# A change to a kernel

A Trainium2 kernel in raw Bass for eight cores. Each change is traced through the code before it is run; then its result is given, and at the end why.

## The inputs

From the reference program:

~~~python
kernel_name = 'mk_seq_preln_d1_jaxref_2048_6dfbfe'
def setup_inputs(seed: int = 0):
    np.random.seed(seed)
    _w = jnp.asarray
    def _L0_attn_setup():
        import jax, jax.numpy as jnp
        import numpy as np
        IN_FEATURES = 2048
        HEAD_NUM = 64
        D = IN_FEATURES // HEAD_NUM
        SCALE = float(np.sqrt(D))
        key = jax.random.key(seed)
        ks = jax.random.split(key, 9)
        F = IN_FEATURES
        x = jax.random.normal(ks[0], (4, 1024, F), dtype=jnp.float32)
        w = lambda k: jax.random.normal(k, (F, F), dtype=jnp.float32) * 0.02
        b = lambda k: jax.random.normal(k, (F,), dtype=jnp.float32) * 0.01
        return {'x': x, 'Wq': w(ks[1]), 'bq': b(ks[2]), 'Wk': w(ks[3]), 'bk': b(ks[4]), 'Wv': w(ks[5]), 'bv': b(ks[6]), 'Wo': w(ks[7]), 'bo': b(ks[8])}
    _L0_attn_in = _L0_attn_setup()
    def _L0_ffn_setup():
        import jax, jax.numpy as jnp
        import numpy as np
        DIM = 2048
        HID = 5632
        ZERO_POINT = 128.0
        def _qlinear(x, wq, scale):
            W = (wq.astype(jnp.float32) - ZERO_POINT) * scale[:, None]
            return jnp.einsum('bsd,hd->bsh', x, W)
        key = jax.random.key(seed)
        ks = jax.random.split(key, 7)
        B, S = (4, 2048)
        sg = jax.random.uniform(ks[1], (HID,)) * (0.02 / np.sqrt(DIM)) + 0.0001
        su = jax.random.uniform(ks[3], (HID,)) * (0.02 / np.sqrt(DIM)) + 0.0001
        sd = jax.random.uniform(ks[5], (DIM,)) * (0.02 / np.sqrt(HID)) + 0.0001
        return {'x': jax.random.normal(ks[0], (B, S, DIM), dtype=jnp.float32), 'wq_gate': jax.random.randint(ks[2], (HID, DIM), 0, 256, dtype=jnp.int32), 's_gate': sg, 'wq_up': jax.random.randint(ks[4], (HID, DIM), 0, 256, dtype=jnp.int32), 's_up': su, 'wq_down': jax.random.randint(ks[6], (DIM, HID), 0, 256, dtype=jnp.int32), 's_down': sd}
    _L0_ffn_in = _L0_ffn_setup()
    _d = {
        "L0_attn_x": _L0_attn_in["x"],
        "L0_attn_Wq": _L0_attn_in["Wq"],
        "L0_attn_bq": _L0_attn_in["bq"],
        "L0_attn_Wk": _L0_attn_in["Wk"],
        "L0_attn_bk": _L0_attn_in["bk"],
        "L0_attn_Wv": _L0_attn_in["Wv"],
        "L0_attn_bv": _L0_attn_in["bv"],
        "L0_attn_Wo": _L0_attn_in["Wo"],
        "L0_attn_bo": _L0_attn_in["bo"],
        "L0_ffn_wq_gate": _L0_ffn_in["wq_gate"],
        "L0_ffn_s_gate": _L0_ffn_in["s_gate"],
        "L0_ffn_wq_up": _L0_ffn_in["wq_up"],
        "L0_ffn_s_up": _L0_ffn_in["s_up"],
        "L0_ffn_wq_down": _L0_ffn_in["wq_down"],
        "L0_ffn_s_down": _L0_ffn_in["s_down"],
    }
    _x0 = _d["L0_attn_x"]
    _d["L0_attn_x"] = jax.random.normal(jax.random.fold_in(jax.random.key(seed), 1), (2, 4096, 2048), dtype=_x0.dtype)
    del _x0
    return _d
~~~

## The kernel

This version passes the check below. Parts that the changes do not touch are left out, as marked.

~~~python
import math
import numpy as np
import concourse.bass as bass
import concourse.mybir as mybir
from concourse.bass_utils import run_bass_kernel_spmd
F32 = mybir.dt.float32
BF16 = mybir.dt.bfloat16
I32 = mybir.dt.int32
AF = mybir.ActivationFunctionType
ALU = mybir.AluOpType
AX = mybir.AxisListType
D = 2048
HID = 5632
NH = 32
NP = 16
TB = 4096
TO = 1024
INVS = 1.0 / math.sqrt(32.0)
EPS = 1e-5
NHC = 44
GRP = 8
NB = 32 * NP
VISIT = (0, 3, 6, 9, 12)
GAPS = [x for x in range(32) if x % 16 not in VISIT]
LATE = 64
def later(p):
    return [(p, "q", 0, ()), (p, "q", 1, ())] + [(p, "k", i, ()) for i in range(8)] + \
           [(p, "v", i, ()) for i in (0, 4, 1, 5, 2, 6, 3, 7)]
PARTS = [
# ... lines 30 to 38 left out
STREAM = [(1, "k", 7, ()), (1, "q", 0, ()), (1, "q", 1, ())]
STREAM += [(1, "v", i, ()) for i in (0, 4, 1, 5, 2, 6, 3, 7)]
STREAM += [g for p in range(2, NP) for g in later(p)]
MAIN = [g for part in PARTS for g in part] + STREAM
VORD = [[i for (p, w, i, _) in MAIN if (p, w) == (x, "v")] for x in range(NP)]
RND = ["QAB", "ABQ"] + ["QAB"] * (NP - 2)
ROUND_AT = {6: (1, "A"), 12: (1, "B"), 19: (1, "Q")}
T_AT = {21: 1}
for _p in range(2, NP):
    ROUND_AT.update({32 * (_p - 1) + _x: (_p, _r) for _x, _r in ((16, "Q"), (25, "A"), (28, "B"))})
    T_AT[32 * (_p - 1) + 30] = _p
SQUARES = {13: (0, (0, 2)), 14: (0, (1, 3)), 24: (1, (0, 2)), 28: (1, (1, 3))}
EVAC = {"q": 4, "k": 2, "v": 1, "n": 1, "t": 1}
HEADN = sum(len(part) for part in PARTS)
FIRST, PER = 16 * 11 - LATE, 16 * 18
def target(b):
    w, k = b // 32, len([x for x in GAPS if x <= b % 32])
    if w == 0:
        return (FIRST * k + 21) // 22
    if w == NP - 1:
        return FIRST + (w - 1) * PER + min(LATE, 8 * k)
    return FIRST + (w - 1) * PER + (PER * k + 21) // 22
def rounds(order):
    return sum(len(sides) for (_, _, _, sides) in order)
def quota(tt):
    if tt < 4:
        return 0
    g = tt // 4 - 1
    count = [16 * len(o) + rounds(o) for o in PARTS]
    return sum(count[:g]) + (count[g] * (tt % 4 + 1) + 3) // 4
GR, BANK, PREV, last = [], [], [], {4: None, 5: None, 6: None, 7: None}
ENDS0, ENDS = [[] for _ in range(33)], [[] for _ in range(NB)]
def ended(group, bank, slot):
    PREV.append(last[bank])
    last[bank] = len(GR)
    GR.append(group)
    BANK.append(bank)
    slot.append(group)
_done = _tt = 0
for _m, (_p, _w, _i, _sides) in enumerate([g for o in PARTS for g in o]):
    for _step in range(16):
        for _r in [_r for (_s, _r) in _sides if _s == _step] + [None]:
            _done += 1
            while _tt < 32 and quota(_tt) < _done:
                _tt += 1
            if _r is not None:
                ended((_p, "t", 0) if _r == "t" else (_p, "n", _r), 4 + (_m + 2) % 4, ENDS0[_tt])
    ended((_p, _w, _i), 4 + _m % 4, ENDS0[_tt])
HEADG = len(GR)
_done = 0
for _b in range(NB):
# ... lines 90 to 92 left out
    if _b in T_AT:
        ended((T_AT[_b], "t", 0), _other, ENDS[_b])
    while _done < target(_b):
        _done += 1
        if _done % 16 == 0:
            _n = _done // 16 - 1
            ended(STREAM[_n][:3], 6 + (HEADN + _n) % 2, ENDS[_b])
GIX = {g: n for n, g in enumerate(GR)}
NG = len(GR)
ON_ACT = [n < HEADG and (p, w) in ((0, "k"), (0, "v"), (1, "k")) for n, (p, w, _) in enumerate(GR)]
EV0, EA0 = [0], [0]
for (_, _w, _), _a in zip(GR, ON_ACT):
    EV0.append(EV0[-1] + (0 if _a else EVAC[_w]))
    EA0.append(EA0[-1] + (EVAC[_w] if _a else 0))
LASTG = [GIX[(p, w, i)] for p in range(NP) for (w, i) in (("q", 1), ("k", 7), ("v", 7))]
FN = list(range(NH - 1)) + [NH + 2, NH + 6]
AHEAD = ((1, 0), (1, 1), (0, 0), (0, 1))
OBANK = [(6, 7, 2, 3), (4, 5, 0, 1), (6, 7, 2, 3), (0, 1, 6, 7), (2, 3, 0, 1), (6, 7, 2, 3), (0, 1, 6, 7),
         (2, 3, 0, 1)]
def aside(b):
    return (60 * len([x for x in GAPS if 17 <= x <= b - 32 * (NP - 1)]) + 10) // 11
XBUF = [g % 6 for g in range(24)] + [0, 1, 3, 4] + [0, 5, 1, 0]
XPREV = [max([h for h in range(g) if XBUF[h] == XBUF[g]], default=None) for g in range(32)]
XTURN = [XBUF[:g + 1].count(XBUF[g]) for g in range(32)]
GROUPS = [list(range(g0, min(g0 + GRP, NHC))) for g0 in range(0, NHC, GRP)]
def build():
    nc = bass.Bass("TRN2", target_bir_lowering=False)
    xb = nc.dram_tensor("xb", [TB, D], F32, kind="ExternalInput")
    wq = nc.dram_tensor("wq", [16, 128, D], F32, kind="ExternalInput")
    wk = nc.dram_tensor("wk", [16, 128, D], F32, kind="ExternalInput")
    wv = nc.dram_tensor("wv", [16, 128, D], F32, kind="ExternalInput")
    wo = nc.dram_tensor("wo", [4, 128, 16 * 512], F32, kind="ExternalInput")
    bq = nc.dram_tensor("bq", [D], F32, kind="ExternalInput")
    bk = nc.dram_tensor("bk", [D], F32, kind="ExternalInput")
    bv = nc.dram_tensor("bv", [D], F32, kind="ExternalInput")
    bo = nc.dram_tensor("bo", [D], F32, kind="ExternalInput")
    wg = nc.dram_tensor("wg", [NHC, D, 128], I32, kind="ExternalInput")
    wu = nc.dram_tensor("wu", [NHC, D, 128], I32, kind="ExternalInput")
    wd = nc.dram_tensor("wd", [NHC, 128, D], I32, kind="ExternalInput")
    sg = nc.dram_tensor("sg", [HID], F32, kind="ExternalInput")
    su = nc.dram_tensor("su", [HID], F32, kind="ExternalInput")
    sd = nc.dram_tensor("sd", [D], F32, kind="ExternalInput")
    out = nc.dram_tensor("out", [TO, D], F32, kind="ExternalOutput")
    WT = {"q": wq, "k": wk, "v": wv}
    featd = nc.dram_tensor("featd", [2, 2, NP, 64, 512], BF16)
    wob = nc.dram_tensor("wob", [4, 128, 16 * 512], BF16)
    PB = 16512
    off = [PB]
    def alloc(name, shape, dtype, at=None):
        a = off[0] if at is None else at
        t = nc.alloc_sbuf_tensor_at(name, shape, dtype, offset=a)
        if at is None:
            per = mybir.dt.size(dtype)
            for s in shape[1:]:
                per *= s
            off[0] = a + ((per + 31) // 32) * 32
        return t
    identb = alloc("identb", [128, 128], BF16)
    identf = alloc("identf", [128, 128], F32)
    onesf = alloc("onesf", [128, 128], F32)
# ... lines 153 to 179 left out
    P_END = off[0]
# ... lines 181 to 183 left out
    FL = R3 + 65536
# ... lines 185 to 192 left out
    sq = [alloc("sq0", [128, 512], BF16), alloc("sq1", [128, 512], BF16)]
    qq[0] = [alloc("qq00", [128, TO], BF16), alloc("qq01", [128, TO], BF16)]
    LA = off[0]
    kk[1] = alloc("kk1", [128, TB], BF16)
    pt = [alloc("pt%d" % i, [128, 2 * TO], BF16) for i in range(4)]
    vv[1] = alloc("vv1", [128, TB], BF16)
    qq[1] = [alloc("qq10", [128, TO], BF16), alloc("qq11", [128, TO], BF16)]
    LB = off[0]
    avs = alloc("avs", [128, 512], F32)
    rcp = alloc("rcp", [128, 512], F32)
    fst = [alloc("fst0", [128, 512], BF16), alloc("fst1", [128, 512], BF16)]
    sq += [alloc("sq2", [128, 512], BF16), alloc("sq3", [128, 512], BF16)]
    assert off[0] <= 229344, off[0]
    XAT = [LA + 8192, LA + 16384, R1 + 98304, R1 + 106496, R1 + 114688, R1 + 122880]
    xst = [alloc("xst%d" % i, [128, D], F32, at=a) for i, a in enumerate(XAT)]
# ... lines 208 to 212 left out
    G1 = FL
    featsT = alloc("featsT", [128, 16 * TO], BF16, at=R2)
    res = alloc("res", [128, 8 * D], F32, at=R3)
    owbf = [alloc("owbf0", [128, 16 * 512], BF16, at=R1),
            alloc("owbf1", [128, 16 * 512], BF16, at=R1 + 16384),
            alloc("owbf2", [128, 16 * 512], BF16, at=G1),
            alloc("owbf3", [128, 16 * 512], BF16, at=G1 + 16384)]
    ln2xT = alloc("ln2xT", [128, 16 * TO], BF16, at=R2)
    ln2st = [alloc("ln2st0", [128, D], BF16, at=LA + 24576),
             alloc("ln2st1", [128, D], BF16, at=LA + 28672)]
    bob = alloc("bob", [128, D], F32, at=R3 + 7 * 8192)
    xlast = alloc("xlast", [128, D], F32, at=LB)
    gub = alloc("gub", [128, GRP * TO], BF16, at=R1)
    wdbA = alloc("wdbA", [128, 4 * D], BF16, at=R1 + 16384)
    wdbB = alloc("wdbB", [128, 4 * D], BF16, at=G1)
    sdb = alloc("sdb", [128, D], F32, at=G1 + 16384)
    wdi = alloc("wdi", [128, D], I32, at=G1 + 24576)
    gsil = alloc("gsil", [128, TO], BF16, at=LA + 32768)
    wgi = [alloc("wgi0", [128, D], I32, at=LA),
           alloc("wgi1", [128, D], I32, at=LA + 24576)]
# ... lines 233 to 235 left out
    wub = alloc("wub", [128, D], BF16, at=LA + 20480)
    assert G1 + 32768 <= LA and LA + 34816 <= LB and LB + 8192 <= 229344
    PSA = nc.alloc_psum_tensor("PSA", [128, 4096], F32)
    def bkf(b, n=1):
        return PSA[:, b * 512:(b + n) * 512]
    def bkb(b, n=1):
        return PSA[:, b * 512:(b + n) * 512].bitcast(BF16)
    ln2x3 = ln2xT.ap().rearrange("p (c t) -> p c t", t=TO)
    fts3 = featsT.ap().rearrange("p (a t) -> p a t", t=TO)
    lnx4 = lnxT.ap().rearrange("p (g i c t) -> p g i c t", g=8, i=4, t=128)
    vch = [t.ap().rearrange("p (c x) -> p c x", x=128) for t in vv]
    spr = spread.ap().rearrange("p (h i s) -> p h i s", h=2, i=3)
    mask2 = mask.ap().rearrange("p (h s) -> p h s", h=2)
    WBUF = {0: wb[0], 1: wb[1], 2: wv0, 3: wb[0], 4: wk1}
    def weight(p, w):
        n = 3 * p + "qkv".index(w)
        return WBUF[n] if n in WBUF else wb[n % 2]
    def wload(p, w):
        n = 3 * p + "qkv".index(w)
        return d_w[n % 5], 16 * (n // 5 + 1)
    def emptied(e, n):
        if ON_ACT[n]:
            e.wait_ge(a_ev, EA0[n + 1])
        else:
            e.wait_ge(v_ev, EV0[n + 1])
    from contextlib import ExitStack
    ctx = ExitStack()
    def sem(name):
        return ctx.enter_context(nc.semaphore(name))
    g_set, g_ident, d_rows, p_rows, a_cols = (sem(n) for n in ("g_set", "g_ident", "d_rows", "p_rows", "a_cols"))
    d_x = [sem("d_x%d" % i) for i in range(6)]
    v_st, v_ag, g_ve, g_rs, g_nm, a_ln = (sem(n) for n in ("v_st", "v_ag", "g_ve", "g_rs", "g_nm", "a_ln"))
    p_lt, v_lt, a_lt = sem("p_lt"), sem("v_lt"), sem("a_lt")
    d_w = [sem("d_w%d" % i) for i in range(5)]
    p_mm, v_ev, a_ev, g_sq = sem("p_mm"), sem("v_ev"), sem("a_ev"), sem("g_sq")
    d_v = [sem("d_v0"), sem("d_v1")]
    v_sp, v_mx, a_nl, a_nr, a_bb = (sem(n) for n in ("v_sp", "v_mx", "a_nl", "a_nr", "a_bb"))
    p_qk, a_ex, p_av, v_av, v_sm, v_rc, v_fn, d_ft = (
        sem(n) for n in ("p_qk", "a_ex", "p_av", "v_av", "v_sm", "v_rc", "v_fn", "d_ft"))
    d_f = [sem("d_f0"), sem("d_f1")]
    d_wc, d_bo, v_bo, p_o, v_o = (sem(n) for n in ("d_wc", "d_bo", "v_bo", "p_o", "v_o"))
    p_pre, v_pre = sem("p_pre"), sem("v_pre")
    d_res = [sem("d_res%d" % i) for i in range(8)]
    d_wo = [sem("d_wo%d" % i) for i in range(4)]
    w_st, w_ag, w_nm, b_lnv, b_rs, b_sh, b_ln, p_l2, v_l2, b_l2 = (
        sem(n) for n in ("w_st", "w_ag", "w_nm", "b_lnv", "b_rs", "b_sh", "b_ln", "p_l2", "v_l2", "b_l2"))
    d_sd, d_dn = sem("d_sd"), sem("d_dn")
    d_g = [sem("d_g0"), sem("d_g1")]
    d_u = [sem("d_u0"), sem("d_u1")]
    a_gw, a_uw, v_dw, p_g, p_u, a_si, v_gu, p_d, v_d, d_out = (
        sem(n) for n in ("a_gw", "a_uw", "v_dw", "p_g", "p_u", "a_si", "v_gu", "p_d", "v_d", "d_out"))
    def sync(e):
        def turn_values(p, g):
            n, s = GIX[(p, "v", g)], VORD[p].index(g) % 2
            emptied(e, n)
            e.dma_start_transpose(out=vch[p % 2][:, 4 * g:4 * g + 4, :],
                                  in_=vts[s][:, :]).then_inc(d_v[s], 16)
        turned = 0
        for g in range(32):
            while turned < 8 and XPREV[g] is not None and 4 * turned + 9 <= XPREV[g]:
                turn_values(0, turned)
                turned += 1
            if XPREV[g] is not None:
                e.wait_ge(a_ln, XPREV[g] + 1)
            e.dma_start(out=xst[XBUF[g]][:, :],
                        in_=xb[g * 128:(g + 1) * 128, :]).then_inc(d_x[XBUF[g]], 16)
        for g in range(turned, 8):
            turn_values(0, g)
        def spill(p, h):
            e.wait_ge(v_fn, FN[2 * p + h + 1])
            e.dma_start(out=featd[h, :, p], in_=fst[h][:, :]).then_inc(d_f[h], 16)
        def load_wo(f):
            e.dma_start(out=owbf[f][:, :], in_=wob[f]).then_inc(d_wo[f], 16)
        for w in range(NP - 1):
            if w >= 1:
                for g in VORD[w][4:]:
                    turn_values(w, g)
                spill(w - 1, 1)
            spill(w, 0)
            for g in VORD[w + 1][:4]:
                turn_values(w + 1, g)
        def load_res(i):
            e.dma_start(out=res[:, i * D:(i + 1) * D] if i < 7 else xlast[:, :],
                        in_=xb[i * 128:(i + 1) * 128, :]).then_inc(d_res[i], 16)
        def load_features(a0, a1):
            for h in range(2):
                for f in range(2):
                    r = 64 * h + 32 * f
                    e.dma_start(out=fts3[r:r + 32, a0:a1, :].rearrange("r a (q t) -> r a q t", q=2),
                                in_=featd[h, f, a0:a1].rearrange(
                                    "a (q r) t -> r a q t", q=2)).then_inc(d_ft, 16)
        w = NP - 1
        late = VORD[w][4:]
        e.wait_ge(d_wc, 256)
        e.wait_ge(p_mm, GIX[(w, "v", 5)] + 1)
        load_wo(0)
        turn_values(w, late[0])
        turn_values(w, late[1])
        spill(w - 1, 1)
        turn_values(w, late[2])
        e.wait_ge(p_mm, GIX[(w, "v", 3)] + 1)
        for h in range(2):
            e.wait_ge(d_f[h], 16 * w)
        load_features(0, 8)
        turn_values(w, late[3])
        load_features(8, w)
        load_wo(1)
        load_res(1)
        load_res(0)
        e.wait_ge(v_ev, EV0[NG])
        e.wait_ge(p_av, 32 * w)
        load_wo(2)
        for s in range(2):
            e.wait_ge(d_v[s], 16 * 4 * NP)
        load_wo(3)
        e.wait_ge(p_mm, NG)
        for i in range(2, 7):
            load_res(i)
        e.wait_ge(v_fn, FN[NH])
        load_res(7)
        e.wait_ge(p_av, NB)
        e.wait_ge(a_ex, 2 * NB)
        for hc in range(NHC):
            if hc == 1:
                e.wait_ge(p_l2, 16)
                e.wait_ge(v_bo, 8)
            if hc >= 2:
                e.wait_ge(a_gw, hc - 1)
            e.dma_start(out=wgi[hc % 2].ap().rearrange("p (c x) -> p c x", x=128),
                        in_=wg[hc].rearrange("(c p) x -> p c x", p=128)).then_inc(d_g[hc % 2], 16)
            if hc >= 2:
                e.wait_ge(a_uw, hc - 1)
            e.dma_start(out=wui[hc % 2].ap().rearrange("p (c x) -> p c x", x=128),
                        in_=wu[hc].rearrange("(c p) x -> p c x", p=128)).then_inc(d_u[hc % 2], 16)
            if hc == 0:
# ... lines 371 to 374 left out
        for i in range(8):
            e.wait_ge(v_d, 16 * (len(GROUPS) - 1) + 2 * i + 2)
            e.dma_start(out=out[i * 128:(i + 1) * 128, :],
                        in_=res[:, i * D:(i + 1) * D]).then_inc(d_out, 16)
        e.wait_ge(d_out, 128)
    def gpsimd(e):
        def load_weight(p, w):
            n = 3 * p + "qkv".index(w)
            if n == 3:
                e.wait_ge(p_mm, LASTG[0] + 1)
            elif n == 5:
                e.wait_ge(p_mm, LASTG[1] + 1)
            elif n == 6:
                e.wait_ge(p_mm, LASTG[3] + 1)
            elif n >= 7:
                e.wait_ge(p_mm, LASTG[n - 2] + 1)
            e.dma_start(out=weight(p, w)[:, :], in_=WT[w][p]).then_inc(wload(p, w)[0], 16)
        def square(p, n, c):
            kind, h = RND[p][n], c // 2
            if kind == "Q":
                emptied(e, GIX[(p, "q", c % 2)])
                src_ = qq[p % 2][h][:, (c % 2) * 512:(c % 2 + 1) * 512]
            else:
                g = c % 2 + 2 * (kind == "B")
                emptied(e, GIX[(p, "k", g)])
# ... lines 400 to 411 left out
        for dst, src in ((ldst[0:16, 0:128], bq), (ldst[32:48, 0:128], bk), (ldst[64:80, 0:128], bv),
                         (lds2[0:44, 0:128], sg), (lds2[64:108, 0:128], su)):
            e.dma_start(out=dst, in_=src.ap().rearrange("(a c) -> a c", c=128)).then_inc(d_rows, 16)
        e.affine_select(out=identb[:, :], in_=identb[:, :], compare_op=ALU.not_equal, fill=1.0,
                        base=0, pattern=[[-1, 128]], channel_multiplier=1).then_inc(g_ident, 1)
# ... lines 417 to 429 left out
        def scale_shift(s):
            k = s % 2
            e.wait_ge(v_ag, s + 1)
            if s >= 2:
                e.wait_ge(g_rs, s - 1)
            e.tensor_scalar(out=vpe[k][:, :], in0=mv[k][:, 1:2], scalar1=EPS, scalar2=None,
                            op0=ALU.add).then_inc(g_ve, 1)
            e.wait_ge(g_ve, s + 1)
            if s >= 2:
                e.wait_ge(a_ln, s - 1)
            e.tensor_tensor(out=rstd[k][:, :], in0=vpe[k][:, :], in1=nhalf[:, :],
                            op=ALU.pow).then_inc(g_rs, 1)
            e.wait_ge(g_rs, s + 1)
            e.tensor_scalar(out=negmr[k][:, :], in0=mv[k][:, 0:1], scalar1=-1.0, scalar2=rstd[k][:, :],
                            op0=ALU.mult, op1=ALU.mult).then_inc(g_nm, 1)
        for s in range(32):
            scale_shift(s)
            if s < 3:
                load_weight(0, "qkv"[s])
            if s == 5:
                load_weight(1, "k")
            if s == 12:
                load_weight(1, "q")
            if s in SQUARES:
                for c in SQUARES[s][1]:
                    square(0, SQUARES[s][0], c)
        for c in (0, 2, 1, 3):
            square(0, 2, c)
        load_weight(1, "v")
        for n in range(3):
            for c in (0, 2, 1, 3):
                square(1, n, c)
        for w in "qk":
            load_weight(2, w)
        for p in range(2, NP):
            load_weight(p, "v")
            for n in range(3):
                for c in (0, 2, 1, 3):
                    square(p, n, c)
                if n < 2 and p < 10:
                    f, a = (p - 2) // 2, 2 * ((p - 2) % 2) + n
                    e.dma_start(out=wob[f][:, a * D:(a + 1) * D],
                                in_=wo[f][:, a * D:(a + 1) * D]).then_inc(d_wc, 16)
            if p + 1 < NP:
                for w in "qk":
                    load_weight(p + 1, w)
        e.wait_ge(p_mm, NG)
        e.dma_start(out=bob[:, :],
                    in_=bo.ap().unsqueeze(0).partition_broadcast(128)).then_inc(d_bo, 16)
        e.wait_ge(p_o, 32)
        e.dma_start(out=sdb[:, :],
                    in_=sd.ap().unsqueeze(0).partition_broadcast(128)).then_inc(d_sd, 16)
    def vector(e):
        def half(p, h, g):
            r, c = (g // 4) * 64, h * 2048 + (g % 4) * 512
            return kk[p % 2][r:r + 64, c:c + 512]
        def empty(p, w, i):
            n = GIX[(p, w, i)]
            ps = bkf(BANK[n])
            e.wait_ge(p_mm, n + 1)
            if w == "q":
                for h in range(2):
                    for r in (0, 64):
                        e.tensor_scalar(out=qq[p % 2][h][r:r + 64, i * 512:(i + 1) * 512],
                                        in0=ps[h * 64:(h + 1) * 64, :],
                                        scalar1=bqs[h * 64:(h + 1) * 64, p:p + 1], scalar2=INVS,
                                        op0=ALU.add, op1=ALU.mult).then_inc(v_ev, 1)
            elif w == "k":
                for h in range(2):
                    e.tensor_scalar(out=half(p, h, i), in0=ps[h * 64:(h + 1) * 64, :],
                                    scalar1=bks[h * 64:(h + 1) * 64, p:p + 1], scalar2=None,
                                    op0=ALU.add).then_inc(v_ev, 1)
            elif w == "v":
                s, k = VORD[p].index(i) % 2, 4 * p + VORD[p].index(i) // 2
                if k >= 1:
                    e.wait_ge(d_v[s], 16 * k)
                e.tensor_scalar(out=vts[s][:, :], in0=ps, scalar1=bvs[:, p:p + 1], scalar2=None,
                                op0=ALU.add).then_inc(v_ev, 1)
            elif w == "n":
                c = "ABQ".index(i)
                if p == 0:
                    e.wait_ge(g_ident, 3)
                elif i == RND[p][0]:
                    e.wait_ge(v_sp, 3 * p)
                    e.wait_ge(p_mm, GIX[(p - 1, "t", 0)] + 1)
                e.reduce_max(out=kqm[:, c:c + 1], in_=ps, axis=AX.X).then_inc(v_ev, 1)
                e.wait_ge(v_ev, EV0[n + 1])
                e.tensor_scalar(out=spr[:, :, c, :], in0=mask2, scalar1=kqm[:, c:c + 1], scalar2=None,
                                op0=ALU.mult).then_inc(v_sp, 1)
            else:
                if p >= 1:
                    e.wait_ge(v_ev, EV0[GIX[(p - 1, "t", 0)] + 1])
                both = ps[:, 0:24].rearrange("p (h x) -> p h x", h=2)
                e.reduce_max(out=kmx[:, :], in_=both[:, :, 0:8], axis=AX.X).then_inc(v_mx, 1)
                e.reduce_max(out=qmx[:, :], in_=both[:, :, 8:12], axis=AX.X).then_inc(v_mx, 1)
                e.wait_ge(v_mx, 2 * p + 2)
                if p >= 1:
                    e.wait_ge(a_nl, p)
                e.tensor_tensor(out=nprod[:, :], in0=kmx[:, :], in1=qmx[:, :],
                                op=ALU.mult).then_inc(v_ev, 1)
        def stats(s):
            e.wait_ge(d_x[XBUF[s]], 16 * XTURN[s])
            if s >= 2:
                e.wait_ge(v_ag, s - 1)
            for i in range(4):
                e.bn_stats(out=stat[s % 2][:, 6 * i:6 * i + 6],
                           in_=xst[XBUF[s]][:, 512 * i:512 * (i + 1)]).then_inc(v_st, 1)
        def mean_variance(s):
            k = s % 2
            e.wait_ge(v_st, 4 * (s + 1))
            if s >= 2:
                e.wait_ge(g_nm, s - 1)
            e.bn_aggr(out=mv[k][:, :], in_=stat[k][:, :]).then_inc(v_ag, 1)
# ... lines 543 to 561 left out
        def copy_out(d):
            e.wait_ge(p_av, 16 * (d + 1))
            if d >= 1:
                e.wait_ge(v_fn, FN[d])
            e.tensor_copy(out=rcp[:, :], in_=bkf(5)).then_inc(v_av, 1)
            e.tensor_copy(out=avs[:, :], in_=bkf(4)).then_inc(v_av, 1)
            e.wait_ge(v_av, 2 * d + 1)
            for r in (0, 64):
                e.tensor_tensor(out=rcp[r:r + 64, :], in0=bkf(5)[64 - r:128 - r, :], in1=rcp[r:r + 64, :],
                                op=ALU.add).then_inc(v_sm, 1)
        def divide(d, k):
            p, h = d // 2, d % 2
            if k < 2:
                r = rcp[:, k * 256:(k + 1) * 256]
                e.wait_ge(v_sm, 2 * (d + 1))
                e.reciprocal(out=r, in_=r).then_inc(v_rc, 1)
                return
            e.wait_ge(v_rc, 2 * (d + 1))
            e.wait_ge(v_av, 2 * (d + 1))
            if p < NP - 1:
                if p >= 1:
                    e.wait_ge(d_f[h], 16 * p)
                e.tensor_tensor(out=fst[h][:, :], in0=avs[:, :], in1=rcp[:, :],
                                op=ALU.mult).then_inc(v_fn, 1)
                return
            for qh in range(2):
                for f in range(2):
                    r, o = 64 * f + 32 * qh, 64 * h + 32 * f
                    e.tensor_tensor(out=featsT[o:o + 32, p * TO + qh * 512:p * TO + (qh + 1) * 512],
                                    in0=avs[r:r + 32, :], in1=rcp[r:r + 32, :],
                                    op=ALU.mult).then_inc(v_fn, 1)
        def add_ahead(n):
            qt, fob = AHEAD[n]
            r = res[:, qt * D + fob * 512:qt * D + (fob + 1) * 512]
            e.wait_ge(d_res[qt], 16)
            e.wait_ge(p_pre, n + 1)
            e.scalar_tensor_tensor(out=r, in0=bkf(6 + n), scalar=0.0, in1=r, op0=ALU.add,
                                   op1=ALU.add).then_inc(v_pre, 1)
        def add_bias(qt):
            r = res[:, qt * D:(qt + 1) * D]
            if qt == 0:
                e.wait_ge(d_bo, 16)
            if qt == 1:
                e.wait_ge(v_pre, 2)
            if qt == 7:
                e.wait_ge(v_bo, 7)
            e.wait_ge(d_res[qt], 16)
            e.tensor_add(r, bob[:, :], xlast[:, :] if qt == 7 else r).then_inc(v_bo, 1)
        for b in range(NB):
            w, x = b // 32, b % 32
            if b >= 16 and b % 16 == 0:
                copy_out(b // 16 - 1)
            for (p, kind, i) in ENDS[b]:
                empty(p, kind, i)
            if b >= 16 and 1 <= b % 16 <= 3:
                divide(b // 16 - 1, b % 16 - 1)
            if w == NP - 1 and x in (21, 26):
                add_ahead((x - 21) // 5)
            if w == NP - 1 and x in (28, 30):
                add_bias((x - 28) // 2)
        copy_out(NH - 1)
        for k in range(3):
            divide(NH - 1, k)
        def keep2(qt):
            e.wait_ge(p_l2, 2 * qt + 1)
            e.tensor_copy(out=ln2x3[:, 0:8, qt * 128:(qt + 1) * 128],
                          in_=bkb(4).rearrange("p (c t) -> p c t", t=128)).then_inc(v_l2, 1)
        def add_projection(qt, fob):
            r = res[:, qt * D + fob * 512:qt * D + (fob + 1) * 512]
            e.wait_ge(p_o, 4 * qt + fob + 1)
            e.scalar_tensor_tensor(out=r, in0=bkf(OBANK[qt][fob]), scalar=0.0, in1=r, op0=ALU.add,
                                   op1=ALU.add).then_inc(v_o, 1)
        for qt in range(2):
# ... lines 635 to 664 left out
        for gi, grp in enumerate(GROUPS):
            for jj, hc in enumerate(grp):
                wslot = (jj % 4) * D
                e.wait_ge(d_dn, 16 * (hc + 1))
                if gi >= 1:
                    e.wait_ge(p_d, 16 * gi)
                else:
                    e.wait_ge(p_o, 32)
                e.scalar_tensor_tensor(out=(wdbA if jj < 4 else wdbB)[:, wslot:wslot + D],
                                       in0=wdi[:, :], scalar=-128.0, in1=sdb[:, :], op0=ALU.add,
                                       op1=ALU.mult).then_inc(v_dw, 1)
# ... lines 676 to 680 left out
            for it in range(16):
# ... lines 682 to 684 left out
                if gi >= 1:
                    e.wait_ge(v_d, (gi - 1) * 16 + it + 1)
                e.scalar_tensor_tensor(out=r, in0=bkf(4 if it % 2 == 0 else 6, 2), scalar=0.0,
                                       in1=r, op0=ALU.add, op1=ALU.add).then_inc(v_d, 1)
    def scalar(e):
        def bias(p):
# ... lines 691 to 700 left out
            if p >= 2:
                e.wait_ge(a_ex, 64 * (p - 1))
            e.activation(out=biasB[p % 2][:, :], in_=nroot[:, :], func=AF.Identity, bias=neg1[:, :],
                         scale=-1.0).then_inc(a_bb, 1)
        def columns():
            e.wait_ge(p_rows, 2)
            e.activation(out=bqs[:, :], in_=bkf(6)[:, 0:16], func=AF.Copy, bias=0.0,
                         scale=INVS).then_inc(a_cols, 1)
            for dst, src in ((bks, bkf(6)[:, 32:48]), (bvs, bkf(6)[:, 64:80]),
                             (sgc, bkf(7)[:, 0:NHC]), (suc, bkf(7)[:, 64:64 + NHC])):
                e.copy(out=dst[:, :], in_=src).then_inc(a_cols, 1)
# ... lines 712 to 714 left out
        def empty(p, w, i):
            n = GIX[(p, w, i)]
            ps = bkf(BANK[n])
            e.wait_ge(p_mm, n + 1)
            if w == "v":
                s, k = VORD[p].index(i) % 2, 4 * p + VORD[p].index(i) // 2
                if k >= 1:
                    e.wait_ge(d_v[s], 16 * k)
                e.activation(out=vts[s][:, :], in_=ps, func=AF.Identity, bias=bvs[:, p:p + 1],
                             scale=1.0).then_inc(a_ev, 1)
            else:
                for h in range(2):
                    r, c = (i // 4) * 64, h * 2048 + (i % 4) * 512
                    e.activation(out=kk[p % 2][r:r + 64, c:c + 512], in_=ps[h * 64:(h + 1) * 64, :],
                                 func=AF.Identity, bias=bks[h * 64:(h + 1) * 64, p:p + 1],
                                 scale=1.0).then_inc(a_ev, 1)
# ... lines 731 to 753 left out
        for b in range(NB):
# ... lines 755 to 757 left out
            for qh in range(2):
                i = 2 * b + qh
                e.wait_ge(p_qk, i + 1)
                if b >= 4:
                    e.wait_ge(p_av, b - 3)
                e.activation(out=pt[b % 4][:, qh * TO:(qh + 1) * TO], in_=bkf(2 * qh, 2), func=AF.Exp,
                             bias=biasB[w % 2][:, x // 16:x // 16 + 1], scale=1.0).then_inc(a_ex, 1)
            if x == 31 and w + 1 < NP:
                bias(w + 1)
        def gate_weight(hc):
            e.wait_ge(d_g[hc % 2], 16 * (hc // 2 + 1))
            if hc >= 1:
                e.wait_ge(p_g, hc)
            e.activation(out=wgb[:, :], in_=wgi[hc % 2][:, :], func=AF.Identity, bias=n128[:, :],
                         scale=1.0).then_inc(a_gw, 1)
        def up_weight(hc):
            e.wait_ge(d_u[hc % 2], 16 * (hc // 2 + 1))
            if hc >= 1:
                e.wait_ge(p_u, hc)
            e.activation(out=wub[:, :], in_=wui[hc % 2][:, :], func=AF.Identity, bias=n128[:, :],
                         scale=1.0).then_inc(a_uw, 1)
        def keep2(qt):
            e.wait_ge(p_l2, 2 * qt + 2)
            e.copy(out=ln2x3[:, 8:16, qt * 128:(qt + 1) * 128],
                   in_=bkb(5).rearrange("p (c t) -> p c t", t=128)).then_inc(b_l2, 1)
# ... lines 783 to 818 left out
    def tensor(e):
        e.wait_ge(g_ident, 2)
        def group(p, w, i):
            n = GIX[(p, w, i)]
            if PREV[n] is not None:
                emptied(e, PREV[n])
            return bkf(BANK[n])
        def norm(p, kind):
            n = RND[p].index(kind)
            ps = group(p, "n", kind)
            e.wait_ge(g_sq, 4 * (3 * p + n + 1))
            if p == 0 and n == 0:
                e.wait_ge(g_set, 14)
            for c in range(4):
                t = e.matmul(ps[32 * c:32 * c + 32, :], halves[:, :], sq[c][:, :], start=True, stop=True)
            t.then_inc(p_mm, 1)
        def spread_maxima(p):
            ps = group(p, "t", 0)
            e.wait_ge(v_sp, 3 * (p + 1))
            e.matmul(ps[:, 0:24], onesf[:, :], spread[:, :], start=True, stop=True).then_inc(p_mm, 1)
        def produce(order, part):
            for (p, w, i, sides) in order:
                ps = group(p, w, i)
                if i == 0:
                    e.wait_ge(*wload(p, w))
                if part is not None:
                    e.wait_ge(v_lt, 4 * (part + 1))
                    e.wait_ge(a_lt, 4 * (part + 1))
                wt = weight(p, w)
                for fi in range(16):
                    for (step, s) in sides:
                        if step == fi and s == "t":
                            spread_maxima(p)
                            yield
# ... lines 853 to 860 left out
                    yield
        def go(gen, count):
            for _ in range(count):
                next(gen, None)
        part = None
        for tt in range(32):
            e.wait_ge(a_ln, tt + 1)
# ... lines 868 to 882 left out
            if tt >= 4:
                g = tt // 4 - 1
                if tt % 4 == 0:
                    part = produce(PARTS[g], g)
                go(part, quota(tt) - quota(tt - 1))
        go(produce(PARTS[7], 7), 16 * len(PARTS[7]) + rounds(PARTS[7]))
        def scores(b):
            w, x = b // 32, b % 32
            h, j = x // 16, x % 16
            if b == 0:
                e.wait_ge(v_lt, 32)
                e.wait_ge(a_lt, 32)
            if x == 0:
                emptied(e, GIX[(w, "k", 7)])
                emptied(e, GIX[(w, "q", 1)])
            for qh in range(2):
                if b >= 1:
                    e.wait_ge(a_ex, 2 * (b - 1) + qh + 1)
                for th in range(2):
                    r = 64 * th
                    c = h * 2048 + j * 128
                    t = e.matmul(bkf(2 * qh + th), kk[w % 2][r:r + 64, c:c + 128],
                                 qq[w % 2][h][r:r + 64, qh * 512:(qh + 1) * 512],
                                 start=True, stop=True)
                t.then_inc(p_qk, 1)
        def weighted(b):
            w, x = b // 32, b % 32
            h, j = x // 16, x % 16
            e.wait_ge(a_ex, 2 * b + 2)
            if h == 0 and j % 4 == 0:
                for g in (j // 4, 4 + j // 4):
                    k = VORD[w].index(g)
                    e.wait_ge(d_v[k % 2], 16 * (4 * w + k // 2 + 1))
            if b == 0:
                e.wait_ge(v_ev, EV0[HEADG])
                e.wait_ge(a_ev, EA0[HEADG])
                e.wait_ge(g_set, 15)
            if j == 0 and b >= 16:
                e.wait_ge(v_av, 2 * (b // 16))
                e.wait_ge(v_sm, 2 * (b // 16))
            for th in range(2):
                c = 128 * (j + 16 * th) + 64 * h
                for qh in range(2):
                    for f in range(2):
                        r = 64 * f + 32 * qh
                        e.matmul(bkf(4)[r:r + 32, :], vv[w % 2][:, c + 32 * f:c + 32 * f + 32],
                                 pt[b % 4][:, qh * TO + th * 512:qh * TO + (th + 1) * 512],
                                 start=(j == 0 and th == 0), stop=(j == 15 and th == 1))
            for qh in range(2):
                for th in range(2):
                    r = 64 * th + 32 * qh
                    t = e.matmul(bkf(5)[r:r + 32, :], ones32[:, :],
                                 pt[b % 4][:, qh * TO + th * 512:qh * TO + (th + 1) * 512],
                                 start=(j == 0), stop=(j == 15))
            t.then_inc(p_av, 1)
        def ahead():
            e.wait_ge(v_ev, EV0[NG])
            for n, (qt, fob) in enumerate(AHEAD):
                e.wait_ge(d_wo[fob], 16)
                if n >= 2:
                    e.wait_ge(v_pre, n - 1)
                for fi in range(15):
                    e.wait_ge(d_ft, 64 if fi < 8 else 128)
                    t = e.matmul(bkf(6 + n % 2), featsT[:, fi * TO + qt * 128:fi * TO + (qt + 1) * 128],
                                 owbf[fob][:, fi * 512:(fi + 1) * 512], start=(fi == 0),
                                 stop=(fi == 14 and n < 2))
                    if fi == 14 and n < 2:
                        t.then_inc(p_pre, 1)
                    yield
        part, first = produce(STREAM, None), ahead()
        through = 0
        for b in range(NB):
            scores(b)
            if b % 16 in VISIT:
                while through < b:
                    weighted(through)
                    through += 1
                if b in ROUND_AT:
                    norm(*ROUND_AT[b])
            else:
                if b in T_AT:
                    spread_maxima(T_AT[b])
                go(part, target(b) - target(b - 1))
                go(first, aside(b) - aside(b - 1))
        while through < NB:
            weighted(through)
            through += 1
        def project(qt, fob, fi, bank):
            return e.matmul(bkf(bank), featsT[:, fi * TO + qt * 128:fi * TO + (qt + 1) * 128],
                            owbf[fob][:, fi * 512:(fi + 1) * 512], start=(fi == 0), stop=(fi == 15))
        def turn2(qt):
            e.wait_ge(b_ln, qt + 1)
            if qt >= 1:
                e.wait_ge(v_l2, qt)
                e.wait_ge(b_l2, qt)
            else:
                e.wait_ge(v_o, 6)
            for hf in range(2):
                for j in range(8):
                    fi = 8 * hf + j
                    t = e.transpose(bkb(4 + hf)[:, j * 128:(j + 1) * 128],
                                    ln2st[qt % 2][:, fi * 128:(fi + 1) * 128], identb[:, :])
                t.then_inc(p_l2, 1)
        e.wait_ge(a_ex, 2 * NB)
        e.wait_ge(d_ft, 128)
        for qt in range(2):
            for fob in (2, 3):
                e.wait_ge(d_wo[fob], 16)
                for fi in range(15):
                    project(qt, fob, fi, OBANK[qt][fob])
        e.wait_ge(v_fn, FN[NH - 1] + 2)
        for fob in range(4):
            project(0, fob, 15, OBANK[0][fob]).then_inc(p_o, 1)
        e.wait_ge(v_av, 2 * NH)
        e.wait_ge(v_sm, 2 * NH)
        e.wait_ge(v_pre, 2)
        for fob in range(2):
            e.matmul(bkf(OBANK[1][fob]), featsT[:, 15 * TO + 128:15 * TO + 256],
                     owbf[fob][:, 15 * 512:16 * 512], start=True, stop=True).then_inc(p_o, 1)
        for fob in (2, 3):
            project(1, fob, 15, OBANK[1][fob]).then_inc(p_o, 1)
        for qt in range(2, 8):
            e.wait_ge(v_fn, FN[NH - 1] + 2 * (qt // 4) + 2)
            for fob in range(4):
                m = 4 * (qt - 2) + fob
                e.wait_ge(v_o, m + 1 if m < 4 else m + 3)
                if (qt, fob) == (3, 2):
                    turn2(1)
                for fi in range(16):
                    t = project(qt, fob, fi, OBANK[qt][fob])
                t.then_inc(p_o, 1)
            turn2(0 if qt == 2 else qt - 1)
        def gate(hc, nh):
            for fi in range(16):
                t = e.matmul(bkf(nh), wgb[:, fi * 128:(fi + 1) * 128],
                             ln2xT[:, fi * TO + nh * 512:fi * TO + (nh + 1) * 512],
                             start=(fi == 0), stop=(fi == 15))
            return t
        def up(hc, nh):
            for fi in range(16):
                t = e.matmul(bkf(2 + nh), wub[:, fi * 128:(fi + 1) * 128],
                             ln2xT[:, fi * TO + nh * 512:fi * TO + (nh + 1) * 512],
                             start=(fi == 0), stop=(fi == 15))
            return t
        e.wait_ge(v_o, 31)
        e.wait_ge(v_l2, 4)
# ... lines 1029 to 1039 left out
        for gi, grp in enumerate(GROUPS):
# ... lines 1041 to 1051 left out
            for it in range(16):
                qt, fh = it // 2, it % 2
                pb = 4 if it % 2 == 0 else 6
                if gi * 16 + it >= 2:
                    e.wait_ge(v_d, gi * 16 + it - 1)
                for jj in range(len(grp)):
                    if it == 0:
                        e.wait_ge(v_gu, grp[jj] + 1)
                        e.wait_ge(v_dw, grp[jj] + 1)
                    wdb = wdbA if jj < 4 else wdbB
                    for nh in range(2):
                        c0 = (jj % 4) * D + fh * 1024 + nh * 512
                        t = e.matmul(bkf(pb + nh),
                                     gub[:, jj * 1024 + qt * 128:jj * 1024 + (qt + 1) * 128],
                                     wdb[:, c0:c0 + 512], start=(jj == 0), stop=(jj == len(grp) - 1))
                t.then_inc(p_d, 1)
    with nc.Block() as blk:
# ... lines 1069 to 1073 left out
    ctx.close()
    return nc
def prep_inputs(L0_attn_x, L0_attn_Wq, L0_attn_bq, L0_attn_Wk, L0_attn_bk,
                L0_attn_Wv, L0_attn_bv, L0_attn_Wo, L0_attn_bo,
# ... lines 1078 to 1081 left out
    def slab16(w):
        return c(np.asarray(w, np.float32).reshape(16, 128, 16, 128).transpose(2, 1, 0, 3).reshape(16, 128, D))
    wo_ = np.asarray(L0_attn_Wo, np.float32).reshape(16, 128, 4, 512)
    shared = {
# ... lines 1086 to 1105 left out
def kernel(**inputs):
    in_maps = prep_inputs(**inputs)
    nc = build()
    res = run_bass_kernel_spmd(nc, in_maps, core_ids=list(range(8)))
    outs = [np.asarray(res.results[i]["out"], dtype=np.float32) for i in range(8)]
    return np.concatenate(outs, axis=0).reshape(2, TB, D)
~~~

## The check

Each version is built for the chip and then run in the instruction-level simulator with its race detector on. The run must end, and the outputs must be finite and agree with the reference within bounds. A version can fail by a data race, a semaphore race, a deadlock, NaN or inf, wrong values, a read of memory that it has not written, or a refusal by the build. The simulator fills memory that was never written with NaN and refuses most reads of bytes that still belong to an earlier tile.

## Change 1, to the kernel above

~~~diff
--- before.py
+++ after.py
@@ -51,13 +51,19 @@
 EVAC = {"q": 4, "k": 2, "v": 1, "n": 1, "t": 1}
 HEADN = sum(len(part) for part in PARTS)
 FIRST, PER = 16 * 11 - LATE, 16 * 18
+PACE0 = {0: 11, 1: 8, 2: 2, 4: 8, 5: 2, 7: 8, 8: 2, 10: 8, 11: 2, 13: 5, 14: 5, 15: 2,
+         17: 8, 18: 2, 20: 8, 21: 2, 23: 8, 24: 2, 26: 8, 27: 2, 29: 4, 30: 4, 31: 1}
+PACE15 = {1: 10, 2: 6, 4: 10, 5: 6, 7: 10, 8: 6, 10: 10, 11: 6}
+ASIDE = {14: 5, 15: 3, 17: 8, 18: 2, 20: 8, 21: 2, 23: 8, 24: 2, 26: 8, 27: 2, 29: 6, 30: 4, 31: 2}
+def upto(pace, x):
+    return sum(n for y, n in pace.items() if y <= x)
 def target(b):
-    w, k = b // 32, len([x for x in GAPS if x <= b % 32])
+    w, x = b // 32, b % 32
     if w == 0:
-        return (FIRST * k + 21) // 22
+        return upto(PACE0, x)
     if w == NP - 1:
-        return FIRST + (w - 1) * PER + min(LATE, 8 * k)
-    return FIRST + (w - 1) * PER + (PER * k + 21) // 22
+        return FIRST + (w - 1) * PER + upto(PACE15, x)
+    return FIRST + (w - 1) * PER + (PER * len([y for y in GAPS if y <= x]) + 21) // 22
 def rounds(order):
     return sum(len(sides) for (_, _, _, sides) in order)
 def quota(tt):
@@ -110,7 +116,8 @@
 OBANK = [(6, 7, 2, 3), (4, 5, 0, 1), (6, 7, 2, 3), (0, 1, 6, 7), (2, 3, 0, 1), (6, 7, 2, 3), (0, 1, 6, 7),
          (2, 3, 0, 1)]
 def aside(b):
-    return (60 * len([x for x in GAPS if 17 <= x <= b - 32 * (NP - 1)]) + 10) // 11
+    return upto(ASIDE, b - 32 * (NP - 1))
+assert upto(PACE0, 31) == FIRST and upto(PACE15, 31) == LATE and upto(ASIDE, 31) == 60
 XBUF = [g % 6 for g in range(24)] + [0, 1, 3, 4] + [0, 5, 1, 0]
 XPREV = [max([h for h in range(g) if XBUF[h] == XBUF[g]], default=None) for g in range(32)]
 XTURN = [XBUF[:g + 1].count(XBUF[g]) for g in range(32)]
@@ -134,7 +141,7 @@
     sd = nc.dram_tensor("sd", [D], F32, kind="ExternalInput")
     out = nc.dram_tensor("out", [TO, D], F32, kind="ExternalOutput")
     WT = {"q": wq, "k": wk, "v": wv}
-    featd = nc.dram_tensor("featd", [2, 2, NP, 64, 512], BF16)
+    featd = nc.dram_tensor("featd", [NP, 128, TO], BF16)
     wob = nc.dram_tensor("wob", [4, 128, 16 * 512], BF16)
     PB = 16512
     off = [PB]
@@ -270,9 +277,10 @@
     p_mm, v_ev, a_ev, g_sq = sem("p_mm"), sem("v_ev"), sem("a_ev"), sem("g_sq")
     d_v = [sem("d_v0"), sem("d_v1")]
     v_sp, v_mx, a_nl, a_nr, a_bb = (sem(n) for n in ("v_sp", "v_mx", "a_nl", "a_nr", "a_bb"))
-    p_qk, a_ex, p_av, v_av, v_sm, v_rc, v_fn, d_ft = (
-        sem(n) for n in ("p_qk", "a_ex", "p_av", "v_av", "v_sm", "v_rc", "v_fn", "d_ft"))
+    p_qk, a_ex, p_av, v_av, v_sm, v_rc, v_fn = (
+        sem(n) for n in ("p_qk", "a_ex", "p_av", "v_av", "v_sm", "v_rc", "v_fn"))
     d_f = [sem("d_f0"), sem("d_f1")]
+    d_ft = [sem("d_ft0"), sem("d_ft1")]
     d_wc, d_bo, v_bo, p_o, v_o = (sem(n) for n in ("d_wc", "d_bo", "v_bo", "p_o", "v_o"))
     p_pre, v_pre = sem("p_pre"), sem("v_pre")
     d_res = [sem("d_res%d" % i) for i in range(8)]
@@ -303,7 +311,10 @@
             turn_values(0, g)
         def spill(p, h):
             e.wait_ge(v_fn, FN[2 * p + h + 1])
-            e.dma_start(out=featd[h, :, p], in_=fst[h][:, :]).then_inc(d_f[h], 16)
+            for f in range(2):
+                r = 64 * h + 32 * f
+                e.dma_start(out=featd[p][r:r + 32, :].rearrange("r (q t) -> q r t", q=2),
+                            in_=fst[h][64 * f:64 * f + 64, :]).then_inc(d_f[h], 16)
         def load_wo(f):
             e.dma_start(out=owbf[f][:, :], in_=wob[f]).then_inc(d_wo[f], 16)
         for w in range(NP - 1):
@@ -318,12 +329,8 @@
             e.dma_start(out=res[:, i * D:(i + 1) * D] if i < 7 else xlast[:, :],
                         in_=xb[i * 128:(i + 1) * 128, :]).then_inc(d_res[i], 16)
         def load_features(a0, a1):
-            for h in range(2):
-                for f in range(2):
-                    r = 64 * h + 32 * f
-                    e.dma_start(out=fts3[r:r + 32, a0:a1, :].rearrange("r a (q t) -> r a q t", q=2),
-                                in_=featd[h, f, a0:a1].rearrange(
-                                    "a (q r) t -> r a q t", q=2)).then_inc(d_ft, 16)
+            e.dma_start(out=fts3[:, a0:a1, :],
+                        in_=featd.ap().rearrange("a p t -> p a t")[:, a0:a1, :]).then_inc(d_ft[a0 // 8], 16)
         w = NP - 1
         late = VORD[w][4:]
         e.wait_ge(d_wc, 256)
@@ -331,15 +338,15 @@
         load_wo(0)
         turn_values(w, late[0])
         turn_values(w, late[1])
+        load_wo(1)
         spill(w - 1, 1)
         turn_values(w, late[2])
         e.wait_ge(p_mm, GIX[(w, "v", 3)] + 1)
         for h in range(2):
-            e.wait_ge(d_f[h], 16 * w)
+            e.wait_ge(d_f[h], 32 * w)
         load_features(0, 8)
         turn_values(w, late[3])
         load_features(8, w)
-        load_wo(1)
         load_res(1)
         load_res(0)
         e.wait_ge(v_ev, EV0[NG])
@@ -444,9 +451,9 @@
                             op0=ALU.mult, op1=ALU.mult).then_inc(g_nm, 1)
         for s in range(32):
             scale_shift(s)
-            if s < 3:
-                load_weight(0, "qkv"[s])
-            if s == 5:
+            if s in (2, 4, 5):
+                load_weight(0, "q" if s == 2 else "k" if s == 4 else "v")
+            if s == 8:
                 load_weight(1, "k")
             if s == 12:
                 load_weight(1, "q")
@@ -580,7 +587,7 @@
             e.wait_ge(v_av, 2 * (d + 1))
             if p < NP - 1:
                 if p >= 1:
-                    e.wait_ge(d_f[h], 16 * p)
+                    e.wait_ge(d_f[h], 32 * p)
                 e.tensor_tensor(out=fst[h][:, :], in0=avs[:, :], in1=rcp[:, :],
                                 op=ALU.mult).then_inc(v_fn, 1)
                 return
@@ -615,8 +622,8 @@
                 empty(p, kind, i)
             if b >= 16 and 1 <= b % 16 <= 3:
                 divide(b // 16 - 1, b % 16 - 1)
-            if w == NP - 1 and x in (21, 26):
-                add_ahead((x - 21) // 5)
+            if w == NP - 1 and x in (21, 25):
+                add_ahead((x - 21) // 4)
             if w == NP - 1 and x in (28, 30):
                 add_bias((x - 28) // 2)
         copy_out(NH - 1)
@@ -942,7 +949,7 @@
                 if n >= 2:
                     e.wait_ge(v_pre, n - 1)
                 for fi in range(15):
-                    e.wait_ge(d_ft, 64 if fi < 8 else 128)
+                    e.wait_ge(d_ft[fi // 8], 16)
                     t = e.matmul(bkf(6 + n % 2), featsT[:, fi * TO + qt * 128:fi * TO + (qt + 1) * 128],
                                  owbf[fob][:, fi * 512:(fi + 1) * 512], start=(fi == 0),
                                  stop=(fi == 14 and n < 2))
@@ -953,7 +960,7 @@
         through = 0
         for b in range(NB):
             scores(b)
-            if b % 16 in VISIT:
+            if b >= 1 and b % 16 in VISIT:
                 while through < b:
                     weighted(through)
                     through += 1
@@ -962,7 +969,7 @@
             else:
                 if b in T_AT:
                     spread_maxima(T_AT[b])
-                go(part, target(b) - target(b - 1))
+                go(part, target(b) - (target(b - 1) if b >= 1 else 0))
                 go(first, aside(b) - aside(b - 1))
         while through < NB:
             weighted(through)
@@ -984,7 +991,8 @@
                                     ln2st[qt % 2][:, fi * 128:(fi + 1) * 128], identb[:, :])
                 t.then_inc(p_l2, 1)
         e.wait_ge(a_ex, 2 * NB)
-        e.wait_ge(d_ft, 128)
+        for i in range(2):
+            e.wait_ge(d_ft[i], 16)
         for qt in range(2):
             for fob in (2, 3):
                 e.wait_ge(d_wo[fob], 16)
~~~

### Trace

1. The hunks in order.
- `PACE0`, `PACE15`, `upto`, `target`: pacing of `STREAM` groups in windows 0 and 15; this sets `ENDS`, `GR`, `GIX`, `PREV` for banks 6 and 7.
- `aside`: pacing of `ahead()`; a new assert.
- `featd` becomes [16,128,1024]; `d_ft` becomes two semaphores.
- `spill`: two DMAs per call on `d_f[h]`; `load_features`: one DMA.
- `load_wo(1)` (writes `owbf1` at `R1 + 16384`) moves up; the `d_f` waits double.
- GpSimd weight loads move later.
- `add_ahead(1)` moves from x=26 to x=25.
- PE: `d_ft` waits; b=0 becomes a gap step.

2. Sums. `FIRST` = 176 − 64 = 112. `PACE0`: 11, then four times 10 gives 51, 5+5+2 gives 63, four times 10 gives 103, 4+4+1 gives 112. `PACE15`: 4×16 = 64. `ASIDE`: 8+40+12 = 60. The assert holds. Keys other than 0 avoid 3, 6, 9, 12, 16, 19, 22, 25, 28, so PE takes every step in a gap branch. At b=0, `go(part, 11)` matches `target(0)` = 11, and `aside` of a negative index is 0.

3. Window 0. New cumulative counts: x0 11, x1 19, x2 21, x4 29, x5 31, x7 39, x10 49, x13 56, x15 63, x17 71, x20 81, x23 91, x26 101, x29 107, x31 112. Groups end at k7: x1, q0: x7, q1: x10, v0: x17, v4: x20, v1: x26, v5: x31. Old counts (112k+21)//22: 16 at x4, 36 at x10, 51 at x14, 67 at x18, 82 at x23, 97 at x27, 112 at x31. Each end is earlier or equal.
Norm rounds at b=6, 12, 19 and T at 21 take bank `_other`, whose lines are left out. Does a round meet a different group in flight? Before b=6: old 21, new 31, group 1 both. Before 12: old 41 (group 2), new 51 (group 3). Before 19: old 67, new 73, group 4. Before 21: old 77 (group 4), new 81 (group 5). The group in flight differs at 12 and 21. `_done` is live in the same loop just above the left-out lines, and `PREV` is built by `ended` in PE's own order, so `group()` waits `emptied(e, PREV[n])` for whichever user came last. The printed lines show no clash; the definition of `_other` is not printed.

4. b=0. After `scores(0)`, PE starts (1,k,7) in bank 6 or 7 behind `emptied(PREV)`, a head group that needs nothing later from PE. `i == 7` skips `wload`, but `wk1` is a separate buffer used by the earlier k groups in `PARTS`; `scores(0)` has already waited `v_lt`, `a_lt` ≥ 32. `weighted` at b=0 ran nothing before (`through < 0`), so no wait is lost.

5. Weight loads. (1,q) at s=12 keeps `p_mm ≥ LASTG[0]+1`. The pair-0 loads move to s=2, 4, 5. PE first consumes weights at tt=4, after `a_ln ≥ 5`. GpSimd reaches s=5 through `v_ag ≥ 6`, `a_ln ≥ 4`; s=8 through `a_ln ≥ 7`. Can PE stall on `wload(1,k)` before ACT passes tile 7? `PARTS[0]` runs in tt 4–7. If it held (1,k,0), the stall would meet whatever `a_ln` waits on; `PARTS` and that part of `scalar` are left out. The old load at s=5 needed `a_ln ≥ 4`. No cycle is visible in the printed lines.

6. Spill layout. Row 64f+32q+r of `fst[h]` goes to `featd[p][64h+32f+r, 512q+t]`: the destination view is [2,32,512], the source 64 partitions × 512, 32768 elements each. This equals the old mapping and the direct write `featsT[o:o + 32, p * TO + qh * 512...]`. The rearrange is on the DRAM side, and each element is named once. The old spill also paired unequal shapes ([2,64,512] against [128,512]). The load reads [128, a, 1024] for a = 0..14, all written by pairs 0..14; the SBUF side steps only inside the partition.

7. `d_f` counts. Each spill adds 32. `divide` for p=1 waits 32, p=14 waits 448. Spill p is issued only after `v_fn` from `divide` p, which came after that wait, so only one pair of DMAs is in flight and the wait is for their full total. Sync waits 32×15 = 480 after spill(14,0) and spill(14,1). `d_ft[0]` and `d_ft[1]` each carry one DMA; fi 0..7 wait the first and fi 8..14 the second. Closed.

8. `load_wo(1)` earlier. Before, it followed `p_mm ≥ GIX[(15,v,3)]+1`, the `d_f` waits and `turn_values(15, 7)`, so every projection matmul had completed. What does it follow now? `late` = [2,6,3,7]. `turn_values(15,6)` waits `emptied` for (15,v,6), so PE has finished groups through v6. Still to run: (15,v,3) and (15,v,7), token groups 3 and 7 of `lnxT`.
`lnx4` is "p (g i c t)" with g=8, 4096×16 bf16 = 131072 bytes, 16384 per g. `owbf0` is at `R1`, `owbf1` at `R1 + 16384`. The address of `lnxT` is left out. Evidence for `R1`: `XAT` runs to `R1 + 122880 + 8192` = `R1 + 131072`, and `XBUF` drops buffers 2–5 late, matching g=6 and 7 being filled last. Then `owbf0` covers g=0 and `owbf1` covers g=1. (15,v,1) precedes v5 in `later`, and `load_wo(0)` already waits v5, so g=1 has no reader left; matmuls complete in program order, as the Trainium skill's TensorE page states. g=3 lies at `R1 + 49152`, which is where `load_features` waits v3, and g=7 at `R1 + 114688`. Neither meets `owbf1`. The source `wob[1]` is covered by `d_wc ≥ 256`.

9. Window 15. Counts: x1 10, x2 16, x5 32, x8 48, x11 64; v2, v6, v3, v7 end at x2, 5, 8, 11 (old 2, 5, 8, 11). `weighted` for j=8 runs at visit x9 and needs v2, v6 turned; j=12 at visit x16 needs v3, v7. Sync's spill(14,1) waits `v_fn`, raised by `divide` at x3. No cycle.

10. `ahead()` now starts at x14. It waits `v_ev ≥ EV0[NG]`, met by the Vector `empty` at x11. `d_wo[1]` and `d_ft[0]`, `d_ft[1]` follow sync waits all met by x11. Cumulative: x14 5, x15 8, x17 16, x18 18, x20 26, x21 28, x23 36, x24 38, x26 46, x27 48, x29 54, x30 58, x31 60.
n=0 (bank 6) ends at step 15 in x17; n=1 (bank 7) at step 30 in x23. n=2 starts at step 31 in x23, waiting `v_pre ≥ 1`. Vector's `add_ahead(0)` at x21 needs `p_pre ≥ 1` (x17), `d_res[1]`, and the preceding `copy_out(30)` needs `p_av ≥ 496`, from visit x16. All are behind PE. n=3 starts at step 46 in x26, waiting `v_pre ≥ 2`; `add_ahead((25-21)//4)` = 1 needs `p_pre ≥ 2` from x23. Banks 6 and 7 are rewritten only after Vector's reads complete. `add_bias(1)` waits `v_pre ≥ 2` before touching `res`.

11. `featsT` is written by the load (a 0..14) and by `divide` (a=15), disjoint columns. The load still follows `p_mm` of v3.

12. Weighing. No printed line gives a fault. The riskiest new access is `load_wo(1)` into `R1 + 16384`, closed by `e.wait_ge(p_mm, GIX[(w, "v", 5)] + 1)` if `lnxT` starts at `R1`. Residual risks are the left-out `_other`, `PARTS` and the build's acceptance of the spill shapes. The forecast is a pass.

Verdict before the run: it passes the check (chance of passing: 74 in 100).

### Result

The version passed the check. It also gave the right result on a Trainium2 chip.

## Why change 1 passed

A near version failed with a semaphore race:

~~~text
SemaphoreRace: PE (I-24233) waits for semaphore $143 d_ft >= 16, which can be met by SP (I-553) (incremented it to 16) and also by SP (I-556) (incremented it to 32): on hardware the wait may pass after either.
~~~

From that version to this one:

~~~diff
--- before.py
+++ after.py
@@ -278,7 +278,8 @@
     d_v = [sem("d_v0"), sem("d_v1")]
     v_sp, v_mx, a_nl, a_nr, a_bb = (sem(n) for n in ("v_sp", "v_mx", "a_nl", "a_nr", "a_bb"))
-    p_qk, a_ex, p_av, v_av, v_sm, v_rc, v_fn, d_ft = (
-        sem(n) for n in ("p_qk", "a_ex", "p_av", "v_av", "v_sm", "v_rc", "v_fn", "d_ft"))
+    p_qk, a_ex, p_av, v_av, v_sm, v_rc, v_fn = (
+        sem(n) for n in ("p_qk", "a_ex", "p_av", "v_av", "v_sm", "v_rc", "v_fn"))
     d_f = [sem("d_f0"), sem("d_f1")]
+    d_ft = [sem("d_ft0"), sem("d_ft1")]
     d_wc, d_bo, v_bo, p_o, v_o = (sem(n) for n in ("d_wc", "d_bo", "v_bo", "p_o", "v_o"))
     p_pre, v_pre = sem("p_pre"), sem("v_pre")
@@ -330,5 +331,5 @@
         def load_features(a0, a1):
             e.dma_start(out=fts3[:, a0:a1, :],
-                        in_=featd.ap().rearrange("a p t -> p a t")[:, a0:a1, :]).then_inc(d_ft, 16)
+                        in_=featd.ap().rearrange("a p t -> p a t")[:, a0:a1, :]).then_inc(d_ft[a0 // 8], 16)
         w = NP - 1
         late = VORD[w][4:]
@@ -949,5 +950,5 @@
                     e.wait_ge(v_pre, n - 1)
                 for fi in range(15):
-                    e.wait_ge(d_ft, 16 if fi < 8 else 32)
+                    e.wait_ge(d_ft[fi // 8], 16)
                     t = e.matmul(bkf(6 + n % 2), featsT[:, fi * TO + qt * 128:fi * TO + (qt + 1) * 128],
                                  owbf[fob][:, fi * 512:(fi + 1) * 512], start=(fi == 0),
@@ -991,5 +992,6 @@
                 t.then_inc(p_l2, 1)
         e.wait_ge(a_ex, 2 * NB)
-        e.wait_ge(d_ft, 32)
+        for i in range(2):
+            e.wait_ge(d_ft[i], 16)
         for qt in range(2):
             for fob in (2, 3):
~~~

The easiest place to break was the feature reload. The passing kernel issued four DMAs per `load_features` call on one `d_ft` and waited `64 if fi < 8 else 128`. This change makes each call one DMA, with `.then_inc(d_ft[a0 // 8], 16)`, and PE waits `e.wait_ge(d_ft[fi // 8], 16)`. Each semaphore has one producer, so 16 means that this load landed.

The near version kept one `d_ft` and waited `16 if fi < 8 else 32`. Between `load_features(0, 8)` and `load_features(8, w)` stands only `turn_values(w, late[3])`, which waits for an evacuation, not for the first load. The message says the wait of I-24233 for 16 can be met by I-553 or I-556; these are the two loads, the only DMAs that increment `d_ft` in that version. The Trainium skill, "DMA: Bandwidth & Descriptors", agrees: with two DMAs in flight on one semaphore, early completions of the later one can fill the count. PE could then read chunks 0 to 7 of `featsT` stale (not run).

The old wait for 64 of 128 had the same shape. No printed line orders its two calls either; that version passed, and no run shows what spared it.

`d_f[h]` also carries two DMAs per spill, but every wait is for the full total (`32 * p`, `32 * w`).

The trace in hindsight. The forecast was right. Step 7 decided it: one DMA per `d_ft` semaphore, `d_f` waited at 32, 448 and 480. It closed that point in one line, and step 12 ranked `load_wo(1)` as riskier than the reload that broke the near version.

One count in step 3 is false: PE runs `spread_maxima` at b=21 before that step's `go`, so the old count before 21 is the one through b=20, (112·14+21)//22 = 72, not 77. The group in flight is 4 either way, so the step's conclusion stands.

Three steps rested on left-out lines: step 3 on `_other`, step 5 on `PARTS` and the `a_ln` waits, step 8 on an inferred `lnxT` address at `R1`. Step 4 assumed earlier k groups in `PARTS`, and step 6 leaned on the old spill for acceptance of unequal shapes. The result settles that the build accepts the spill, that the run ends, and that the detector saw no race on `owbf1` or banks 6 and 7.

To carry over. When a change merges, splits or recounts DMAs on a semaphore, check for each wait whether it is for the total of all DMAs that can be in flight on it. A wait for part of the total can be settled by its own semaphore per DMA, or by the later DMA's increment ordered after that wait or after the earlier DMA's increments.
